# A change to a kernel

A Trainium2 kernel in raw Bass. Each change is traced through the code before it is run; then its result is given, and at the end why.

## The inputs

The reference program's inputs, by name, type and shape:

~~~text
x: float32 [32, 32, 256]
ctx_768: float32 [32, 257, 192]
L0_xattn_Wq: float32 [256, 1024]
L0_xattn_Wk: float32 [192, 1024]
L0_xattn_Wv: float32 [192, 1024]
L0_xattn_Wo: float32 [1024, 256]
L0_xattn_bo: float32 [256]
L0_attn_W_qkv: float32 [256, 768]
L0_attn_b_qkv: float32 [768]
L0_attn_W_out: float32 [256, 256]
L0_attn_b_out: float32 [256]
L0_attn_rel_bias: float32 [513, 16]
L0_ffn_w_gate: float32 [704, 256]
L0_ffn_w_up: float32 [704, 256]
L0_ffn_w_down: float32 [256, 704]
L1_xattn_Wq: float32 [256, 256]
L1_xattn_bq: float32 [256]
L1_xattn_Wk: float32 [192, 256]
L1_xattn_bk: float32 [256]
L1_xattn_Wv: float32 [192, 256]
L1_xattn_bv: float32 [256]
L1_xattn_Wo: float32 [256, 256]
L1_xattn_bo: float32 [256]
L1_attn_Wq: float32 [256, 256]
L1_attn_Wk: float32 [256, 256]
L1_attn_Wv: float32 [256, 256]
L1_attn_gamma: float32 [1]
L1_ffn_W: float32 [256, 256]
L1_ffn_b: float32 [256]
L1_ffn_V_r: float32 [256, 32]
L1_ffn_C: float32 [256, 32]
L2_xattn_w_q: float32 [256, 1024]
L2_xattn_w_k: float32 [192, 1024]
L2_xattn_w_v: float32 [192, 1024]
L2_xattn_w_o: float32 [1024, 256]
L2_xattn_b_o: float32 [256]
L2_attn_key_w: float32 [256, 256]
L2_attn_key_b: float32 [256]
L2_attn_vq_w: float32 [512, 256]
L2_attn_out_w: float32 [256, 256]
L2_attn_out_b: float32 [256]
L2_ffn_gate_w: float32 [256, 8]
L2_ffn_gate_b: float32 [8]
L2_ffn_w1: float32 [8, 256, 1024]
L2_ffn_b1: float32 [8, 1024]
L2_ffn_w2: float32 [8, 1024, 256]
L2_ffn_b2: float32 [8, 256]
L3_xattn_ln1_g: float32 [256]
L3_xattn_ln1_b: float32 [256]
L3_xattn_ln2_g: float32 [192]
L3_xattn_ln2_b: float32 [192]
L3_xattn_Wq: float32 [256, 256]
L3_xattn_bq: float32 [256]
L3_xattn_Wk: float32 [192, 256]
L3_xattn_bk: float32 [256]
L3_xattn_Wv: float32 [192, 256]
L3_xattn_bv: float32 [256]
L3_xattn_Wo: float32 [256, 256]
L3_xattn_bo: float32 [256]
L3_attn_Wq: float32 [256, 256]
L3_attn_bq: float32 [256]
L3_attn_Wk: float32 [256, 256]
L3_attn_bk: float32 [256]
L3_attn_Wv: float32 [256, 256]
L3_attn_bv: float32 [256]
L3_attn_Wo: float32 [256, 256]
L3_attn_bo: float32 [256]
L3_ffn_Wg: float32 [256, 8]
L3_ffn_bg: float32 [8]
L3_ffn_W1: float32 [8, 256, 1024]
L3_ffn_b1: float32 [8, 1024]
L3_ffn_W2: float32 [8, 1024, 256]
L3_ffn_b2: float32 [8, 256]
~~~

## The kernel

This version passes the check below. Parts that the changes do not touch are left out, as marked.

~~~python
from contextlib import ExitStack
import numpy as np
import concourse.bass as bass
from concourse import mybir
ALU = mybir.AluOpType
ACT = mybir.ActivationFunctionType
F32 = mybir.dt.float32
F32R = mybir.dt.float32r
U32 = mybir.dt.uint32
BF16 = mybir.dt.bfloat16
F16 = mybir.dt.float16
AX = mybir.AxisListType
P = 128
BATCH, SEQ, D = 32, 32, 256
TOKENS = BATCH * SEQ
TILES = TOKENS // P
PER_TILE = P // SEQ
CD = D // P
HALF = 512
# ... lines 20 to 29 left out
        self.xnT = ctx.enter_context(nc.sbuf_tensor("xnT", [P, CD, TOKENS], F32))
        self.ident = ctx.enter_context(nc.sbuf_tensor("ident", [P, P], F32))
# ... lines 32 to 35 left out
        self.banks = ctx.enter_context(nc.psum_tensor("banks", [P, 8, 512], F32))
        self.bank = [self.banks[:, i, :] for i in range(8)]
    def keep_busy(self, n, bank):
        same = self.ident[:, :].bitcast(BF16)
        for _ in range(n):
            self.nc.tensor.matmul(self.bank[bank][:, 0:2 * P], same[:, 0:P], same[:, 0:2 * P], start=True, stop=True)
# ... lines 42 to 45 left out
        self.core, self.ctx, self.name, self.sems = core, ctx, name, []
        ctx.callback(self.end)
    def end(self):
        core, nc = self.core, self.core.nc
# ... lines 50 to 52 left out
        core.resting = [nc.alloc_semaphore(f"{self.name}_rests{k}", num=sem.num) for k, sem in enumerate(self.sems)]
    def sb(self, name, shape, dt=F32):
        return self.ctx.enter_context(self.core.nc.sbuf_tensor(f"{self.name}_{name}", shape, dt))
    def sem(self, name):
        self.sems.append(self.core.nc.alloc_semaphore(f"{self.name}_{name}"))
        return self.sems[-1]
class Chain:
    def __init__(self, eng, sem, start=0):
        self.eng, self.sem, self.n, self.start = eng, sem, 0, start
# ... lines 62 to 67 left out
    def __init__(self, st, twice=False, shared=False, first=False):
        self.core, self.twice, self.first = st.core, twice, first
# ... lines 70 to 141 left out
        core = self.core
# ... lines 143 to 156 left out
    def act(self, act, group=None):
        core = self.core
        if self.by_act and not group:
            self.act_tiles(act)
        for g in range(TILES // 4) if group is None else [group]:
            act.wait_ge(self.turned, g + 1)
            for c in range(CD):
                core.nc.scalar.copy(core.xnT[:, c, g * HALF:(g + 1) * HALF],
                                    core.bank[2 * g + c][:, :]).then_inc(self.xnT_ready, 1)
def stage_low_rank(core):
    nc, d = core.nc, core.dram
    LOADS = 4
    with ExitStack() as ctx:
        st = Stage(core, ctx, "lowrank")
        ln = Norm(st, shared=True)
# ... lines 172 to 177 left out
        loaded = st.sem("loaded")
# ... lines 179 to 181 left out
        y_done = st.sem("y_done")
        x_done = st.sem("x_done")
# ... lines 184 to 233 left out
    PIECES, RING, FIRST, STEPS = 12, 3, 10, 8
    def __init__(self, core, ctx):
        self.core = core
# ... lines 237 to 240 left out
        self.loaded = ctx.enter_context(core.nc.semaphore("fp4_w_loaded"))
# ... lines 242 to 252 left out
        self.core, self.KV = core, core.dram["ctx_768"].shape[1]
# ... lines 254 to 259 left out
def stage_wide_attention(core, name, wq, wk, wv, wo, bo, first, cn=None, qw=None):
# ... lines 261 to 273 left out
    EXP, NORM, TURN, PV, OUT = 1, 2, 3, 6, 6
    SPLIT = 10
    PIECES = 4
    FOLD = (4, 10, 12, 14)
# ... lines 278 to 280 left out
    with ExitStack() as ctx:
        st = Stage(core, ctx, name)
        ln = Norm(st, shared=True, first=first)
        wq_s = st.sb("wq", [P, CD, INNER])
        wo_s = st.sb("wo", [P, QCH, D])
        bo_s = st.sb("bo", [P, D])
        wk_s = st.sb("wk", [P, QCH, 2 * P])
# ... lines 288 to 295 left out
        qT = st.sb("qT", [P, QCH, P])
# ... lines 297 to 299 left out
        probs = st.sb("probs", [P, RING, KV])
        probsT = [st.sb(f"probsT_{n}", [P, PAIRS, 2, 2, P], F32R) for n in ("hi", "lo")]
        psum = st.sb("psum", [P, RING])
        rsum = st.sb("rsum", [P, RING])
        oT = [st.sb(f"oT{n}", [P, GROUPS * GROUP, PER_TILE, SEQ]) for n in (1, 2)]
        aT = st.sb("aT", [P, QCH, P])
        if cn:
            KCH = cn.KCH
# ... lines 308 to 330 left out
        bo_loaded, bo_added = st.sem("bo_loaded"), st.sem("bo_added")
# ... lines 332 to 339 left out
        qk_hi_ready, qk_ready = st.sem("qk_hi_ready"), st.sem("qk_ready")
        scores_done, negmax_ready = st.sem("scores_done"), st.sem("negmax_ready")
        probs_ready, rsum_ready, norm_ready = st.sem("probs_ready"), st.sem("rsum_ready"), st.sem("norm_ready")
        turned = st.sem("turned")
        probsT_hi_ready, probsT_ready = st.sem("probsT_hi_ready"), st.sem("probsT_ready")
        pv_done, oT_ready = st.sem("pv_done"), st.sem("oT_ready")
        aT_ready, x_done = st.sem("aT_ready"), st.sem("x_done")
        banks = [b[:, :] for b in core.bank]
# ... lines 348 to 595 left out
            def values(j, part):
                m = part // 2
                if part == 0:
                    pe.wait_ge(wv_loaded, 48)
                    pe.wait_ge(oT_ready, (j + 1) * UNITS)
                    if j:
                        pe.wait_ge(x_done, j)
                elif part == 2:
                    pe.wait_ge(aT_ready, j * 2 + 1)
                for k in range(part % 2 * 2, part % 2 * 2 + 2):
                    for v, o in [(wv1, oT[0]), (wv2, oT[1])]:
                        for c in range(2):
                            h = (m * QM + k) * 2 + c
                            mm = nc.tensor.matmul(M2[c * HD:(c + 1) * HD, k * P:(k + 1) * P], v[:, h * HD:(h + 1) * HD],
                                                  o[:, group_of(h // 8 * 2, h % 2) * GROUP + h % 8 // 2],
                                                  start=(v is wv1), stop=(v is wv2), tile_position=(0, c * HD))
                if part % 2:
                    mm.then_inc(m2_filled, 1)
# ... lines 614 to 683 left out
            def values(j, m):
                act.wait_ge(m2_filled, j * 3 + m + 1)
                nc.scalar.copy(aT[:, m * QM:(m + 1) * QM, :].rearrange("p k n -> p (k n)"), M2).then_inc(aT_ready, 1)
# ... lines 687 to 847 left out
def stage_clipped_attention(core, name, wq, wk, wv, wo, bo, bq, bk, bv, clamp):
    nc, d = core.nc, core.dram
    HEADS, GROUP, HD = 16, 4, 16
    KV, CTX = d["ctx_768"].shape[1:]
    C2 = CTX - P
    KE = KV + 1
    HPC = P // HD
    STRIP = 32
    SHARE = STRIP // HD
    SCALE = HD ** -0.5
    GROUPS = HEADS // GROUP
    UNITS = PER_TILE * GROUPS
    ALL = TILES * UNITS
    RING, PAIRS = 4, 3
    EXP, NORM, TURN, PV, OUT = 1, 2, 4, 6, 6
    Q_STEP, Q_TAKE, Q_SPLIT, BLOCKS_AT = 1, 2, 3, 4
    VALUES, TAKE, PROJECT, ADD = (6, 8), (7, 9), 10, 11
    BLOCKS, FIRST = PER_TILE * CD * 2, CD
    with ExitStack() as ctx:
        st = Stage(core, ctx, name)
        ln = Norm(st)
        wq_s = st.sb("wq", [P, CD, D])
        wo_s = st.sb("wo", [P, CD, D])
        bo_s = st.sb("bo", [P, D])
        wk_s = st.sb("wk", [P, 2, D])
# ... lines 873 to 876 left out
        own = st.sb("own", [P, HPC])
# ... lines 878 to 881 left out
        kT = st.sb("kT", [P, 2, CD, 2, KE], F32R)
# ... lines 883 to 887 left out
        probs = st.sb("probs", [P, RING, KV])
        probsT = [st.sb(f"probsT_{n}", [P, PAIRS, 2, 2, P], F32R) for n in ("hi", "lo")]
        psum = st.sb("psum", [P, RING])
        rsum = st.sb("rsum", [P, RING])
        oT = [st.sb(f"oT{n}", [P, HEADS, PER_TILE, SEQ]) for n in (1, 2)]
# ... lines 893 to 896 left out
        bo_loaded, bo_added = st.sem("bo_loaded"), st.sem("bo_added")
# ... lines 898 to 904 left out
        scores_done, clamp_done, negmax_ready = st.sem("scores_done"), st.sem("clamp_done"), st.sem("negmax_ready")
        probs_ready, rsum_ready, norm_ready = st.sem("probs_ready"), st.sem("rsum_ready"), st.sem("norm_ready")
        turned = st.sem("turned")
        probsT_hi_ready, probsT_ready = st.sem("probsT_hi_ready"), st.sem("probsT_ready")
        pv_done, oT_ready = st.sem("pv_done"), st.sem("oT_ready")
        aT_ready, x_done = st.sem("aT_ready"), st.sem("x_done")
        banks = [b[:, :] for b in core.bank]
# ... lines 912 to 917 left out
        def spread_queries(eng, j, i):
# ... lines 919 to 921 left out
            to = q_blocks[:, j % 2, c, part, b].rearrange("p (h q) -> p h q", q=SEQ)
# ... lines 923 to 993 left out
        def _(pe):
# ... lines 995 to 1057 left out
            def values(j, m):
                if m == 0:
                    pe.wait_ge(wv_loaded, 64)
                    pe.wait_ge(oT_ready, (j + 1) * UNITS)
                    if j:
                        pe.wait_ge(x_done, j)
                else:
                    pe.wait_ge(aT_ready, j * 2 + 1)
                for i in range(SHARE):
                    for v, o in [(wv1, oT[0]), (wv2, oT[1])]:
                        for c in range(0, P, STRIP):
                            h = m * HPC + c // HD + i
                            mm = nc.tensor.matmul(M2[c:c + STRIP, 0:P], v[:, h, :], o[:, h, :, :], start=(i == 0 and v is wv1),
                                                  stop=(i == SHARE - 1 and v is wv2), tile_position=(0, c))
                mm.then_inc(m2_filled, 1)
# ... lines 1073 to 1104 left out
        def _(act):
            def queries(j):
# ... lines 1107 to 1111 left out
                for c in range(CD):
                    nc.scalar.activation(qs[:, j % 2, c, :], QB[:, c * P:(c + 1) * P], ACT.Identity, bias=bq_now[:, c:c + 1],
                                         scale=SCALE).then_inc(qs_ready, 1)
# ... lines 1115 to 1129 left out
            def out(n):
# ... lines 1131 to 1136 left out
                for k in range(2):
                    nc.scalar.activation(oT[k][:, heads, b, :], by_head(OB[:, k * 2 * P:(k + 1) * 2 * P]), ACT.Identity,
                                         bias=last[:, k, j * PER_TILE + b:j * PER_TILE + b + 1]).then_inc(oT_ready, 1)
            def values(j, m):
                act.wait_ge(m2_filled, j * 3 + m + 1)
                nc.scalar.activation(aT[:, m, :], M2[:, 0:P], ACT.Identity, bias=bv_s[:, m:m + 1]).then_inc(aT_ready, 1)
# ... lines 1143 to 1230 left out
def stage_attn0(core, qw):
    nc, d = core.nc, core.dram
    HEADS, HD = 16, 16
    SCALE = HD ** -0.5
    PAIR = 2
    ROWS = PAIR * HD
    GROUPS = P // ROWS
    GW = GROUPS * HD
    RING, VRING = 4, 3
    SUM, TURN, VALUES, PV, WO, ADD = 1, 2, 1, 3, 4, 5
    with ExitStack() as ctx:
        st = Stage(core, ctx, "attn0")
        ln = Norm(st, shared=True)
# ... lines 1244 to 1249 left out
        qT = st.sb("qT", [P, CD, TOKENS])
# ... lines 1251 to 1255 left out
        probs = st.sb("probs", [P, RING, HEADS, SEQ])
        probsT = st.sb("probsT", [P, 2, GROUPS, P])
        rsum = st.sb("rsum", [P, 2, HEADS])
        psum = st.sb("psum", [P, 2, HEADS])
        oT = st.sb("oT", [P, 2, CD, P])
        w_loaded, b_loaded, loaded = st.sem("w_loaded"), st.sem("b_loaded"), st.sem("loaded")
        bk_ready, v_zero, bo_added = st.sem("bk_ready"), st.sem("v_zero"), st.sem("bo_added")
        k_done, q_done, k_ready, q_ready = st.sem("k_done"), st.sem("q_done"), st.sem("k_ready"), st.sem("q_ready")
        scores_done, rel_ready, max_ready, sub_ready = st.sem("scores_done"), st.sem("rel_ready"), st.sem("max_ready"), st.sem("sub_ready")
        probs_ready, psum_ready, rsum_ready, norm_ready = st.sem("probs_ready"), st.sem("psum_ready"), st.sem("rsum_ready"), st.sem("norm_ready")
        turned, probsT_ready = st.sem("turned"), st.sem("probsT_ready")
        v_done, v_ready = st.sem("v_done"), st.sem("v_ready")
        pv_done, oT_ready = st.sem("pv_done"), st.sem("oT_ready")
        y_done, x_done = st.sem("y_done"), st.sem("x_done")
        bank = core.bank
        TB, OB, VB, Y = bank[4:8]
# ... lines 1272 to 1312 left out
        def _(pe):
# ... lines 1314 to 1351 left out
            def values(t):
                if t:
                    pe.wait_ge(v_ready, t)
                for b in range(PER_TILE):
                    for k in range(CD):
                        for h in range(GROUPS):
                            half, i = divmod(h, PAIR)
                            of = w[:, k, 2 * D + half * P:2 * D + (half + 1) * P].rearrange("p (g i e) -> p i g e", i=PAIR, e=HD)[:, i]
                            mm = nc.tensor.matmul(VB[h * SEQ:(h + 1) * SEQ, b * GW:(b + 1) * GW], core.xnT[:, k, seq_of(t, b)], of,
                                                  start=(k == 0), stop=(k == CD - 1), tile_position=(0, h * SEQ))
                mm.then_inc(v_done, 1)
            def probs_values(t):
                pe.wait_ge(probsT_ready, t + 1)
                pe.wait_ge(v_ready, t + 1)
                if t:
                    pe.wait_ge(oT_ready, t)
                else:
                    pe.wait_ge(q_ready, 2 * CD)
                for c in range(CD):
                    for b in range(PER_TILE):
                        for k in range(2):
                            g = c * 2 + k
                            mm = nc.tensor.matmul(OB[k * GW:(k + 1) * GW, c * P + b * SEQ:c * P + (b + 1) * SEQ],
                                                  v_own[:, t % VRING, b, g].rearrange("p h e -> p (h e)"),
                                                  probsT[:, t % 2, g, b * SEQ:(b + 1) * SEQ], start=True, stop=True, tile_position=(0, k * GW))
                mm.then_inc(pv_done, 1)
            def project(t):
                pe.wait_ge(oT_ready, t + 1)
                if t:
                    pe.wait_ge(x_done, t)
                else:
                    pe.wait_ge(loaded, 64)
                for c in range(CD):
                    mm = nc.tensor.matmul(Y[:, 0:D], oT[:, t % 2, c, :], wo[:, c, :], start=(c == 0), stop=(c == CD - 1))
                mm.then_inc(y_done, 1)
# ... lines 1387 to 1394 left out
            for s in range(TILES + WO):
# ... lines 1396 to 1405 left out
                if 0 <= s - VALUES < TILES:
                    values(s - VALUES)
# ... lines 1408 to 1412 left out
        def _(act):
            def keys(n, c):
                act.wait_ge(k_done, n * CD + c + 1)
                for i in range(PAIR):
                    nc.scalar.activation(k_one[:, c, i, n * HALF:(n + 1) * HALF], KB, ACT.Identity, bias=bk[:, c, i:i + 1],
                                         scale=odd[:, i:i + 1]).then_inc(k_ready, 1)
            def probs_turned(t):
                act.wait_ge(turned, t + 1)
                if t >= 2:
                    act.wait_ge(pv_done, t - 1)
                nc.scalar.copy(probsT[:, t % 2, :, :].rearrange("p g n -> p (g n)"), TB).then_inc(probsT_ready, 1)
            def values(t):
                act.wait_ge(v_done, t + 1)
                if t >= VRING:
                    act.wait_ge(pv_done, t - VRING + 1)
                for h in range(GROUPS):
                    r = slice(h * SEQ, (h + 1) * SEQ)
                    done = nc.scalar.copy(v_own[r, t % VRING, :, :, h, :].rearrange("p b g e -> p (b g) e"),
                                          VB[r, 0:PER_TILE * GW].rearrange("p (n e) -> p n e", e=HD))
                done.then_inc(v_ready, 1)
            def exp(t):
                act.wait_ge(sub_ready, t + 1)
                if t >= RING:
                    act.wait_ge(turned, t - RING + 1)
                nc.scalar.activation(probs[:, t % RING], s_sub[:, t % 2], ACT.Exp).then_inc(probs_ready, 1)
            def out(t):
                act.wait_ge(pv_done, t + 1)
                if t >= 2:
                    act.wait_ge(y_done, t - 1)
                for c in range(CD):
                    done = nc.scalar.activation(oT[:, t % 2, c, :], OB[:, c * P:(c + 1) * P], ACT.Identity, bias=bv[:, c:c + 1])
                done.then_inc(oT_ready, 1)
# ... lines 1445 to 1450 left out
            for s in range(TILES + PV):
# ... lines 1452 to 1455 left out
                if 0 <= s - VALUES < TILES:
                    values(s - VALUES)
# ... lines 1458 to 1462 left out
        def _(dve):
            def queries(n, c):
                dve.wait_ge(q_done, n * CD + c + 1)
                nc.vector.tensor_scalar(qT[:, c, n * HALF:(n + 1) * HALF], QB, b_cols[:, c:c + 1], SCALE, ALU.add, ALU.mult).then_inc(q_ready, 1)
            def largest(t):
                z = t % 2
                dve.wait_ge(scores_done, t + 1)
                if t >= 2:
                    dve.wait_ge(sub_ready, t - 1)
# ... lines 1472 to 1475 left out
            def sums(t):
                z = t % 2
                dve.wait_ge(probs_ready, t + 1)
                if t >= 2:
                    dve.wait_ge(norm_ready, t - 1)
                nc.vector.tensor_reduce(psum[:, z], probs[:, t % RING], AX.X, ALU.add).then_inc(psum_ready, 1)
                dve.wait_ge(psum_ready, t + 1)
                nc.vector.reciprocal(rsum[:, z], psum[:, z]).then_inc(rsum_ready, 1)
            def add(t):
                dve.wait_ge(bo_added, t + 1)
                dve.wait_ge(y_done, t + 1)
                nc.vector.tensor_tensor(core.x[:, t, :], core.x[:, t, :], Y[:, 0:D], ALU.add).then_inc(x_done, 1)
            ln.dve(dve)
            dve.wait_ge(b_loaded, 32)
            for c in range(CD):
                queries(0, c)
            dve.wait_ge(loaded, 64)
            for s in range(TILES + ADD):
                if s < TILES:
                    largest(s)
                if 1 <= s <= CD:
                    queries(1, s - 1)
                if 0 <= s - SUM < TILES:
                    sums(s - SUM)
                if s >= ADD:
                    add(s - ADD)
def stage_one_head(core, name, wq, wk, wv, wo, b_qkv, bo, gamma, ew=None):
    nc, d = core.nc, core.dram
    soft_theta = gamma is None
# ... lines 1505 to 1513 stand in the diff
        probs = st.sb("probs", [P, TILES, SEQ])
        psum = st.sb("psum", [P, TILES])
        rsum = st.sb("rsum", [P, TILES])
# ... lines 1517 to 1522 stand in the diff
        probs_ready = st.sem("probs_ready")
        probsT_zero = st.sem("probsT_zero")
        probsT_ready = st.sem("probsT_ready")
        pv_done = st.sem("pv_done")
        x_done = st.sem("x_done")
# ... lines 1528 to 1668 stand in the diff
            nc.vector.tensor_tensor(sub[:, :, :], logits, smax[:, :].unsqueeze(2).broadcast_to([P, TILES, SEQ]),
                                    ALU.subtract).then_inc(sub_ready, 1)
            dve.wait_ge(probs_ready, 1)
            dve.wait_ge(probsT_zero, 1)
            for b in range(PER_TILE):
                r = slice(b * SEQ, (b + 1) * SEQ)
                last = nc.vector.transpose(probsT[r, :, r], probs[r, :, :])
# ... lines 1676 to 1707 stand in the diff
    SIXTH = 1.0 / 6.0
    BELOW = 1.0 - 2.0 ** -24
    TOP = 2.0 ** 22
    def __init__(self, st, n):
        self.nc, blocks = st.core.nc, n // self.BLOCK
        self.amax, self.rscale = st.sb("fp4_amax", [P, blocks]), st.sb("fp4_rscale", [P, blocks])
        self.scale = st.sb("fp4_scale", [P, 2, blocks])
        self.mag, self.top = st.sb("fp4_mag", [P, n]), st.sb("fp4_top", [P, n])
        self.q = st.sb("fp4_q", [P, 2, n], BF16)
        self.mag_ready, self.q_ready = st.sem("fp4_mag_ready"), st.sem("fp4_q_ready")
        self.q_signed, self.done = st.sem("fp4_q_signed"), st.sem("fp4_done")
    def by_block(self, a):
        return a.rearrange("p (k i) -> p k i", i=self.BLOCK)
    def wide(self, a, n):
        return a[:, 0:n // self.BLOCK].unsqueeze(2).broadcast_to([P, n // self.BLOCK, self.BLOCK])
    def dve(self, dve, step, src, size, size_ready, k, n):
        nc, blocks = self.nc, n // self.BLOCK
        mag, top, q = self.mag[:, 0:n], self.top[:, 0:n], self.q[:, k % 2, 0:n]
        scale = self.scale[:, k % 2, 0:blocks]
        step(nc.vector.tensor_reduce(self.amax[:, 0:blocks], self.by_block(src), AX.X, ALU.max, apply_absolute_value=True))
        if k >= 2:
            dve.wait_ge(self.done, k - 1)
        step(nc.vector.tensor_scalar(scale, self.amax[:, 0:blocks], self.SIXTH, 1e-12, ALU.mult, ALU.max))
        step(nc.vector.reciprocal(self.rscale[:, 0:blocks], scale))
# ... lines 1732 to 1738 left out
    def pool(self, pool, out, sign, sign_ready, k, n):
# ... lines 1740 to 1744 left out
        nc.gpsimd.tensor_tensor(self.by_block(out), self.by_block(q), self.wide(self.scale[:, k % 2], n), ALU.mult).then_inc(self.done, 1)
def stage_fp4_ffn(core, qw):
# ... lines 1747 to 1756 left out
    with ExitStack() as ctx:
        st = Stage(core, ctx, "fp4")
        ln = Norm(st)
# ... lines 1760 to 1763 left out
        xqT = st.sb("xqT", [P, CD, TOKENS])
# ... lines 1765 to 1772 left out
        y_done, x_done = st.sem("y_done"), st.sem("x_done")
        steps = st.sem("dve_steps")
        bank = [b[:, :] for b in core.bank]
# ... lines 1776 to 1807 left out
        def _(pe):
            def turn_x(k):
                pe.wait_ge(fp4.done, X_AT[k] + 1)
                if k:
                    pe.wait_ge(turned_ready, WJOBS + k)
                for c in range(CD):
                    for z in range(2):
                        mm = nc.tensor.transpose(XT[:, (c * 2 + z) * P:(c * 2 + z + 1) * P], core.xn[:, 2 * k + z, c * P:(c + 1) * P], core.ident[:, :])
# ... lines 1816 to 1832 left out
            def down(t):
                pe.wait_ge(hT_ready, 2 * (t + 1))
                if t >= 2:
                    pe.wait_ge(x_done, t - 1)
# ... lines 1837 to 1841 left out
                mm.then_inc(y_done, 1)
            def turn_h(t):
                pe.wait_ge(fp4.done, h_at(t) + 1)
                if t:
                    pe.wait_ge(hT_ready, 2 * t)
                for k in range(FCH):
                    mm = nc.tensor.transpose(HT[k // 4][0:rows_of(k), (k % 4) * P:(k % 4 + 1) * P], hq[:, t % 2, k * P:k * P + rows_of(k)],
                                             core.ident[:, :])
# ... lines 1850 to 1949 left out
def stage_scan(core, cw, xw):
    nc, d = core.nc, core.dram
    HD = 16
    HALVES = CD * 2
# ... lines 1954 to 1956 left out
    BIT = OWN // BITS * STEP
    SLOTS = 3
    RING = 4
    LAG = 3
    EVICT, QSUM, OUT = 4, 6, (8, 10, 12, 14)
    with ExitStack() as ctx:
        st = Stage(core, ctx, "scan")
        ln = Norm(st, shared=True)
# ... lines 1965 to 1975 left out
        qT = st.sb("qT", [P, HALVES, HALF])
        own_v = st.sb("own_v", [P, 2, HALF])
        state = st.sb("state", [P, RING, OWN, STEP])
        product = st.sb("product", [P, RING, HALF])
        spread = product[:, :, :].rearrange("p r (e m) -> p (r e) m", m=P)
        hT = st.sb("hT", [P, CD, TOKENS])
        w_loaded, spread_loaded, loaded = st.sem("w_loaded"), st.sem("spread_loaded"), st.sem("loaded")
        unread = st.sb("unread", [P, 1])
        bo_added = st.sem("bo_added")
# ... lines 1985 to 1994 left out
        y_done, x_done = st.sem("y_done"), st.sem("x_done")
        bank = [b[:, :] for b in core.bank]
        SPREAD, SUM = [bank[0:2], bank[2:4], bank[4:6]], bank[6:8]
# ... lines 1998 to 2036 left out
        def _(pe):
# ... lines 2038 to 2050 left out
            def spread_out(k):
# ... lines 2052 to 2056 left out
                for g in range(BITS):
                    now, to = slice(g * BIT, (g + 1) * BIT), SPREAD[k % SLOTS][g][:, 0:BIT]
# ... lines 2059 to 2169 left out
        self.core, self.E, self.wg_dram, self.bg_dram, self.logits = st.core, experts, wg, bg, logits[:, 0:TILES * experts]
# ... lines 2171 to 2173 left out
        self.of, self.left, self.equal = st.sb("gate_of", full), st.sb("gate_left", full), st.sb("gate_equal", full)
# ... lines 2175 to 2183 left out
        self.loaded, self.const_ready = st.sem("gate_loaded"), st.sem("gate_const_ready")
# ... lines 2185 to 2198 left out
        core, nc, E = self.core, self.core.nc, self.E
# ... lines 2200 to 2218 left out
    def act(self, act):
        act.wait_ge(self.gap_ready, 1)
        self.core.nc.scalar.activation(self.second[:, :], self.gap[:, :], ACT.Exp).then_inc(self.exp_ready, 1)
# ... lines 2222 to 2230 left out
        for k, left in enumerate([self.of, self.left]):
# ... lines 2232 to 2251 left out
    def __init__(self, core, outer, name, experts, spare, sums=None):
        nc = core.nc
        self.core, self.E, self.SPARE = core, experts, spare
# ... lines 2255 to 2264 left out
        core = self.core
# ... lines 2266 to 2272 left out
class CapacityWeights:
# ... lines 2274 to 2276 left out
        self.core, self.d = core, d
# ... lines 2278 to 2283 left out
        self.loaded = [outer.enter_context(nc.semaphore(f"moecap_w_loaded{e}")) for e in range(self.E)]
    def rest(self, st):
# ... lines 2286 to 2300 left out
def stage_moe_capacity(core, cw):
    nc, d = core.nc, core.dram
    E, FF, FCH, CAPACITY, rows = cw.E, cw.FF, cw.FCH, cw.CAPACITY, cw.rows
    TOP, PARTS, XS, YS = 2, 2, 3, 2
    HC = CAPACITY // PARTS
    BLOCKS, PICKS = E * PARTS, TOP * TILES
    with ExitStack() as ctx:
        st = Stage(core, ctx, "moecap")
        cw.rest(st)
        ln = Norm(st)
        bank = [b[:, :] for b in core.bank]
        UP, XT, YT, YO = bank[0:4], bank[4], bank[5], bank[6]
# ... lines 2313 to 2321 left out
        ranks, part, own = st.sb("ranks", [P, PICKS]), st.sb("part", [P, PICKS]), st.sb("own", [P, PICKS])
# ... lines 2323 to 2332 left out
        loaded = st.sem("loaded")
# ... lines 2334 to 2539 left out
        self.core, self.d = core, d
# ... lines 2541 to 2546 left out
        self.loaded = ctx.enter_context(nc.semaphore("moe_w_loaded"))
# ... lines 2548 to 2552 left out
def stage_moe(core, ew):
# ... lines 2554 to 2557 left out
    HF = FCH // 2
    PICKS, MOST = TOP * TILES, TOKENS // P
    with ExitStack() as ctx:
        st = Stage(core, ctx, "moe")
        ln = Norm(st)
        bank = [b[:, :] for b in core.bank]
# ... lines 2564 to 2575 left out
        part, own, begins = st.sb("part", [P, PICKS]), st.sb("own", [P, PICKS]), st.sb("begins", [P, PICKS])
# ... lines 2577 to 2592 left out
        loaded = st.sem("loaded")
# ... lines 2594 to 2800 left out
class ShortWeights:
    PARTS = 17
    def __init__(self, core, ctx):
        self.core = core
        self.CTX = CTX = core.dram["ctx_768"].shape[2]
        self.AUG, self.C2 = CTX + 2, CTX - P
        sb = lambda name, shape: ctx.enter_context(core.nc.sbuf_tensor(f"xattn3_{name}", shape, F32))
        self.wq, self.wo, self.wkT = sb("wq", [P, CD, D]), sb("wo", [P, CD, D]), sb("wkT", [P, CD, self.AUG])
# ... lines 2809 to 2814 left out
        self.loaded = ctx.enter_context(core.nc.semaphore("xattn3_loaded"))
# ... lines 2816 to 2837 left out
def stage_xattn3(core, cn, xw):
    nc, d = core.nc, core.dram
    KV, CTX = d["ctx_768"].shape[1:]
    KCH = cn.KCH
    C1, C2, AUG = P, CTX - P, CTX + 2
    K2 = AUG - C1
    RING, PAIRS = 3, TILES // 2
    SCALE = D ** -0.5
    with ExitStack() as ctx:
        st = Stage(core, ctx, "xattn3")
        ln = Norm(st, twice=True)
        wq, wo, wkT, wk1, wk2, wv1, wv2 = xw.wq, xw.wo, xw.wkT, xw.wk1, xw.wk2, xw.wv1, xw.wv2
# ... lines 2850 to 2854 left out
        xT, qT = st.sb("xT", [P, CD, TOKENS]), st.sb("qT", [P, CD, TOKENS])
        qk1, qk2 = st.sb("qk1", [P, TOKENS]), st.sb("qk2", [K2, TOKENS])
        scaled = st.sb("scaled", [P, 2, KV])
        probs = st.sb("probs", [P, 2, KV])
        negmax, rsum, shift = st.sb("negmax", [P, 2]), st.sb("rsum", [P, 2]), st.sb("shift", [P, 2])
# ... lines 2860 to 2877 left out
        SB, TB, OT, OB, A, Y = bank[0:2], bank[2], bank[3], bank[4:6], bank[6], bank[7]
# ... lines 2879 to 2994 left out
            def values(n):
                pe.wait_ge(oT_ready, 4 * (n + 1))
                if n:
                    pe.wait_ge(aT_ready, 2 * n)
                else:
                    pe.wait_ge(qk_ready, 4)
                for j in range(CD):
                    out = A[:, j * 2 * P:(j + 1) * 2 * P]
                    nc.tensor.matmul(out, wv1[:, j * P:(j + 1) * P], oT1[:, n % 2].rearrange("p t n -> p (t n)"), start=True, stop=False)
                    mm = nc.tensor.matmul(out, wv2[:, j * P:(j + 1) * P], oT2[:, n % 2].rearrange("p t n -> p (t n)"), start=False, stop=True)
                mm.then_inc(a_done, 1)
# ... lines 3006 to 3073 left out
            def values(n):
                act.wait_ge(a_done, n + 1)
                if n >= 2:
                    act.wait_ge(y_done, n - 1)
                for j in range(CD):
                    nc.scalar.activation(aT[:, n % 2, j, :], A[:, j * 2 * P:(j + 1) * 2 * P], ACT.Identity, bias=bv[:, j:j + 1]).then_inc(aT_ready, 1)
# ... lines 3080 to 3254 left out
~~~

## The check

Each version is built for the chip and then run in the instruction-level simulator with its race detector on. The run must end, and the outputs must be finite and agree with the reference within bounds. A version can fail by a data race, a semaphore race, a deadlock, NaN or inf, wrong values, a read of memory that it has not written, or a refusal by the build. The simulator fills memory that was never written with NaN and refuses most reads of bytes that still belong to an earlier tile.

## Change 1, to the kernel above

~~~diff
--- before.py
+++ after.py
@@ -1505,9 +1505,9 @@
     with ExitStack() as ctx:
         st = Stage(core, ctx, name)
         ln = Norm(st, shared=True)
-        w = st.sb("w", [P, CD, 3 * D])
-        qT = st.sb("qT", [P, CD, TOKENS])
-        kT = st.sb("kT", [P, CD, TOKENS])
+        wq_s, wk_s, wv_s = [st.sb(n, [P, CD, D]) for n in ("wq", "wk", "wv")]
+        qk = st.sb("qk", [P, CD, D])
+        tT = st.sb("tT", [P, CD, TOKENS])
         v = core.xn if soft_theta else st.sb("v", [P, TILES, D])
         sub = st.sb("sub", [P, TILES, SEQ])
         smax = st.sb("smax", [P, TILES])
@@ -1517,6 +1517,7 @@
         probsT = st.sb("probsT", [P, TILES, P])
         loaded = st.sem("loaded")
         qk_done, qk_ready = st.sem("qk_done"), st.sem("qk_ready")
+        t_done, t_ready = st.sem("t_done"), st.sem("t_ready")
         v_done, v_ready = st.sem("v_done"), st.sem("v_ready")
         scores_done = st.sem("scores_done")
         sub_ready = st.sem("sub_ready")
@@ -1528,141 +1529,171 @@
         steps = st.sem("dve_steps")
         if soft_theta:
             wo_s, bo_s, b_s = st.sb("wo", [P, CD, D]), st.sb("bo", [P, D]), st.sb("b", [P, 3 * CD])
+            bq_wide, bv_wide = st.sb("bq_wide", [P, CD, P]), st.sb("bv_wide", [P, CD, P])
+            vo, key_b, query_b = st.sb("vo", [P, CD, D]), st.sb("key_b", [P, CD]), st.sb("query_b", [P, CD, SEQ])
+            both_b, half_b, out_b = st.sb("both_b", [P, 1]), st.sb("half_b", [P, 1]), st.sb("out_b", [P, D])
             th_half, th_full = st.sb("th_half", [P, TILES * SEQ]), st.sb("th_full", [P, TILES * SEQ])
             relu, theta = st.sb("relu", [P, TILES * SEQ]), st.sb("theta", [P, TILES * SEQ])
-            o, oT = st.sb("o", [P, 2, D]), st.sb("oT", [P, 2, CD, P])
-            tanh_ready, o_ready, o_turned = st.sem("tanh_ready"), st.sem("o_ready"), st.sem("o_turned")
-            oT_ready, y_done, bo_added = st.sem("oT_ready"), st.sem("y_done"), st.sem("bo_added")
+            wide_ready, folded, fold_ready = st.sem("wide_ready"), st.sem("folded"), st.sem("fold_ready")
+            vo_done, vo_ready, out_b_ready = st.sem("vo_done"), st.sem("vo_ready"), st.sem("out_b_ready")
+            relu_ready, tanh_ready, bo_added = st.sem("relu_ready"), st.sem("tanh_ready"), st.sem("bo_added")
             LOADS = 8
         else:
+            vo = wv_s
             gamma_s, x_plus, rgamma = st.sb("gamma", [P, 1]), st.sb("x_plus", [P, TILES, D]), st.sb("rgamma", [P, TILES])
             x_plus_ready = st.sem("x_plus_ready")
             LOADS = 4
-        bank = [b[:, :] for b in core.bank]
-        S = bank[0][:, 0:TILES * SEQ]
+        bank = core.bank
+        QK, VO, FOLD, OUT = bank[4], bank[5], bank[6][:, 0:2 * CD + 1], bank[6][:, D:2 * D]
+        S = bank[7][:, 0:TILES * SEQ]
         block = ctx.enter_context(nc.Block())
         @block.sync
         def _(sp):
-            for n, m in enumerate([wq, wk, wv]):
-                sp.dma_start(w[:, :, n * D:(n + 1) * D], m.rearrange("(c p) n -> p c n", p=P)).then_inc(loaded, 16)
+            for to, m in [(wq_s, wq), (wk_s, wk)]:
+                sp.dma_start(to[:, :, :], m.rearrange("(c p) n -> p c n", p=P)).then_inc(loaded, 16)
+            if soft_theta:
+                for n in range(3):
+                    sp.dma_start(b_s[:, n * CD:(n + 1) * CD], b_qkv[n]).then_inc(loaded, 16)
+            sp.dma_start(wv_s[:, :, :], wv.rearrange("(c p) n -> p c n", p=P)).then_inc(loaded, 16)
             if soft_theta:
                 sp.dma_start(wo_s[:, :, :], wo.rearrange("(c p) n -> p c n", p=P)).then_inc(loaded, 16)
                 sp.dma_start(bo_s[:, :], bo.partition_broadcast(P)).then_inc(loaded, 16)
-                for n in range(3):
-                    sp.dma_start(b_s[:, n * CD:(n + 1) * CD], b_qkv[n]).then_inc(loaded, 16)
                 ew.sp(sp)
             else:
                 sp.dma_start(gamma_s[:, :], gamma.partition_broadcast(P)).then_inc(loaded, 16)
         @block.gpsimd
         def _(pool):
             ln.pool(pool)
+            if soft_theta:
+                pool.wait_ge(loaded, 16 * LOADS)
+                for to, at in ((bq_wide, 0), (bv_wide, 2 * CD)):
+                    nc.gpsimd.tensor_copy(to[:, :, :], b_s[:, at:at + CD].unsqueeze(2).broadcast_to([P, CD, P])).then_inc(wide_ready, 1)
             nc.gpsimd.memset(probsT[:, :, :], 0.0).then_inc(probsT_zero, 1)
             ln.all_ready(pool)
             if soft_theta:
-                pool.wait_ge(loaded, 16 * LOADS)
+                pool.wait_ge(out_b_ready, 1)
                 for t in range(TILES):
-                    nc.gpsimd.tensor_tensor(core.x[:, t, :], core.x[:, t, :], bo_s[:, :], ALU.add).then_inc(bo_added, 1)
+                    nc.gpsimd.tensor_tensor(core.x[:, t, :], core.x[:, t, :], out_b[:, :], ALU.add).then_inc(bo_added, 1)
             else:
                 nc.gpsimd.tensor_tensor(x_plus[:, :, :], core.x[:, :, :], core.xn[:, :, :], ALU.add).then_inc(x_plus_ready, 1)
         @block.tensor
         def _(pe):
+            def product(out, left, right):
+                for c in range(CD):
+                    for k in range(CD):
+                        mm = nc.tensor.matmul(out[:, c * D:(c + 1) * D], left[:, k, c * P:(c + 1) * P], right[:, k, :],
+                                              start=(k == 0), stop=(k == CD - 1))
+                return mm
+            def fold_biases():
+                pe.wait_ge(wide_ready, 2)
+                for c in range(CD):
+                    for k in range(CD):
+                        nc.tensor.matmul(FOLD[:, c:c + 1], wk_s[:, k, c * P:(c + 1) * P], b_s[:, k:k + 1], start=(k == 0), stop=(k == CD - 1))
+                for c in range(CD):
+                    for k in range(CD):
+                        nc.tensor.matmul(FOLD[:, CD + c:CD + c + 1], wq_s[:, k, c * P:(c + 1) * P], b_s[:, CD + k:CD + k + 1],
+                                         start=(k == 0), stop=(k == CD - 1))
+                for k in range(CD):
+                    nc.tensor.matmul(FOLD[:, 2 * CD:2 * CD + 1], bq_wide[:, k, :], b_s[:, CD + k:CD + k + 1], start=(k == 0), stop=(k == CD - 1))
+                for k in range(CD):
+                    mm = nc.tensor.matmul(OUT, bv_wide[:, k, :], wo_s[:, k, :], start=(k == 0), stop=(k == CD - 1))
+                mm.then_inc(folded, 1)
             ln.warm(pe, 7)
+            pe.wait_ge(loaded, 16 * LOADS)
+            product(QK, wq_s, wk_s).then_inc(qk_done, 1)
             ln.pe(pe)
-            pe.wait_ge(loaded, 16 * LOADS)
+            if soft_theta:
+                fold_biases()
+                product(VO, wv_s, wo_s).then_inc(vo_done, 1)
+            pe.wait_ge(qk_ready, 1)
             for n in range(2):
                 pe.wait_ge(ln.xnT_ready, CD * (n + 1))
-                for f in range(4):
-                    k = 4 * n + f
-                    if k >= 2:
-                        pe.wait_ge(qk_ready, k - 1)
+                for f in range(CD):
                     for c in range(CD):
-                        mm = nc.tensor.matmul(bank[4 + k % 2], w[:, c, f * P:(f + 1) * P], core.xnT[:, c, n * HALF:(n + 1) * HALF],
+                        mm = nc.tensor.matmul(bank[2 * n + f], qk[:, c, f * P:(f + 1) * P], core.xnT[:, c, n * HALF:(n + 1) * HALF],
                                               start=(c == 0), stop=(c == CD - 1))
-                    mm.then_inc(qk_done, 1)
-                    if k >= 2:
-                        pe.wait_ge(v_ready, k - 1)
-                    out = bank[6 + k % 2][:, 0:D]
-                    for c in range(CD):
-                        mm = nc.tensor.matmul(out, core.xnT[:, c, k * P:(k + 1) * P], w[:, c, 2 * D:3 * D], start=(c == 0),
-                                              stop=(c == CD - 1))
-                    mm.then_inc(v_done, 1)
-            pe.wait_ge(qk_ready, 8)
-            pe.wait_ge(v_ready, 8)
+                    mm.then_inc(t_done, 1)
             for t in range(TILES):
+                if t % 4 == 0:
+                    pe.wait_ge(t_ready, CD * (t // 4 + 1))
+                for b in range(PER_TILE):
+                    own = slice(t * P + b * SEQ, t * P + (b + 1) * SEQ)
+                    parts = [(tT[:, c, own], core.xnT[:, c, own]) for c in range(CD)]
+                    if soft_theta:
+                        if t == 0 and b == 0:
+                            pe.wait_ge(fold_ready, 3)
+                        parts += [(core.xnT[:, c, own], query_b[:, c, :]) for c in range(CD)]
+                    for k, (left, right) in enumerate(parts):
+                        mm = nc.tensor.matmul(S[b * SEQ:(b + 1) * SEQ, t * SEQ:(t + 1) * SEQ], left, right, start=(k == 0),
+                                              stop=(k == len(parts) - 1), tile_position=(0, b * SEQ))
+            mm.then_inc(scores_done, 1)
+            if soft_theta:
+                pe.wait_ge(vo_ready, 1)
+            for t in range(TILES):
+                if t >= 2:
+                    pe.wait_ge(v_ready, t - 1)
                 for c in range(CD):
-                    for b in range(PER_TILE):
-                        own = slice(t * P + b * SEQ, t * P + (b + 1) * SEQ)
-                        mm = nc.tensor.matmul(S[b * SEQ:(b + 1) * SEQ, t * SEQ:(t + 1) * SEQ], qT[:, c, own], kT[:, c, own],
-                                              start=(c == 0), stop=(c == CD - 1), tile_position=(0, b * SEQ))
-            mm.then_inc(scores_done, 1)
-            core.keep_busy(38 if soft_theta else 20, 5)
+                    mm = nc.tensor.matmul(bank[4 + t % 2][:, 0:D], core.xnT[:, c, t * P:(t + 1) * P], vo[:, c, :], start=(c == 0),
+                                          stop=(c == CD - 1))
+                mm.then_inc(v_done, 1)
             pe.wait_ge(probsT_ready, 1)
-            for s in range(TILES + (2 if soft_theta else 0)):
-                if s < TILES:
-                    t = s
-                    if t >= 2:
-                        pe.wait_ge(o_ready if soft_theta else x_done, t - 1)
-                    nc.tensor.matmul(bank[2 + t % 2][:, 0:D], probsT[:, t, :], v[:, t, :], start=True, stop=True).then_inc(pv_done, 1)
-                if soft_theta and 1 <= s <= TILES:
-                    t = s - 1
-                    pe.wait_ge(o_ready, t + 1)
-                    if t >= 2:
-                        pe.wait_ge(oT_ready, t - 1)
-                    for c in range(CD):
-                        mm = nc.tensor.transpose(bank[4 + t % 2][:, c * P:(c + 1) * P], o[:, t % 2, c * P:(c + 1) * P], core.ident[:, :])
-                    mm.then_inc(o_turned, 1)
-                if soft_theta and s >= 2:
-                    t = s - 2
-                    pe.wait_ge(oT_ready, t + 1)
-                    if t >= 2:
-                        pe.wait_ge(x_done, t - 1)
-                    y = bank[6 + t % 2][:, 0:D]
-                    for c in range(CD):
-                        mm = nc.tensor.matmul(y, oT[:, t % 2, c, :], wo_s[:, c, :], start=(c == 0), stop=(c == CD - 1))
-                    mm.then_inc(y_done, 1)
+            for t in range(TILES):
+                pe.wait_ge(v_ready, t + 1)
+                if t >= 2:
+                    pe.wait_ge(x_done, t - 1)
+                nc.tensor.matmul(bank[t % 2][:, 0:D], probsT[:, t, :], v[:, t, :], start=True, stop=True).then_inc(pv_done, 1)
         @block.scalar
         def _(act):
-            ln.act(act)
+            def values(t):
+                act.wait_ge(v_done, t + 1)
+                nc.scalar.copy(v[:, t, :], bank[4 + t % 2][:, 0:D]).then_inc(v_ready, 1)
+            ln.act(act, 0)
+            act.wait_ge(qk_done, 1)
+            nc.scalar.copy(qk[:, :, :].rearrange("p c n -> p (c n)"), QK).then_inc(qk_ready, 1)
+            ln.act(act, 1)
+            if soft_theta:
+                act.wait_ge(vo_done, 1)
+                nc.scalar.copy(vo[:, :, :].rearrange("p c n -> p (c n)"), VO).then_inc(vo_ready, 1)
+                act.wait_ge(fold_ready, 4)
+                act.wait_ge(relu_ready, 1)
+                nc.scalar.activation(th_half[:, :], S, ACT.Tanh, bias=half_b[:, 0:1], scale=0.5).then_inc(tanh_ready, 1)
+                nc.scalar.activation(th_full[:, :], S, ACT.Tanh, bias=both_b[:, 0:1]).then_inc(tanh_ready, 1)
+            FIRST = 2 if soft_theta else 1
             for t in range(TILES):
-                act.wait_ge(v_done, t + 1)
-                nc.scalar.copy(v[:, t, :], bank[6 + t % 2][:, 0:D]).then_inc(v_ready, 1)
-            if soft_theta:
-                act.wait_ge(loaded, 16 * LOADS)
-                act.wait_ge(scores_done, 1)
-                nc.scalar.activation(th_half[:, :], S, ACT.Tanh, scale=0.5).then_inc(tanh_ready, 1)
-                nc.scalar.activation(th_full[:, :], S, ACT.Tanh).then_inc(tanh_ready, 1)
-            act.wait_ge(sub_ready, 1)
-            nc.scalar.activation(probs[:, :, :], sub[:, :, :], ACT.Exp).then_inc(probs_ready, 1)
-            if soft_theta:
-                for t in range(TILES):
-                    act.wait_ge(o_turned, t + 1)
-                    if t >= 2:
-                        act.wait_ge(y_done, t - 1)
-                    for c in range(CD):
-                        done = nc.scalar.activation(oT[:, t % 2, c, :], bank[4 + t % 2][:, c * P:(c + 1) * P], ACT.Identity,
-                                                    bias=b_s[:, 2 * CD + c:2 * CD + c + 1])
-                    done.then_inc(oT_ready, 1)
+                if t == FIRST:
+                    act.wait_ge(sub_ready, 1)
+                    nc.scalar.activation(probs[:, :, :], sub[:, :, :], ACT.Exp).then_inc(probs_ready, 1)
+                values(t)
         @block.vector
         def _(dve):
             ln.dve(dve)
             step = Chain(dve, steps)
-            dve.wait_ge(loaded, 16 * LOADS)
-            for k in range(8):
-                n, f = divmod(k, 4)
-                dve.wait_ge(qk_done, k + 1)
-                to = [qT, kT][f // 2][:, f % 2, n * HALF:(n + 1) * HALF]
+            if soft_theta:
+                dve.wait_ge(folded, 1)
+                nc.vector.tensor_copy(key_b[:, :], FOLD[:, 0:CD]).then_inc(fold_ready, 1)
+                nc.vector.tensor_copy(query_b[:, :, :], FOLD[:, CD:2 * CD].unsqueeze(2).broadcast_to([P, CD, SEQ])).then_inc(fold_ready, 1)
+                nc.vector.tensor_copy(both_b[:, :], FOLD[:, 2 * CD:2 * CD + 1]).then_inc(fold_ready, 1)
+                nc.vector.tensor_scalar(half_b[:, :], FOLD[:, 2 * CD:2 * CD + 1], 0.5, None, ALU.mult).then_inc(fold_ready, 1)
+                nc.vector.tensor_tensor(out_b[:, :], bo_s[:, :], OUT, ALU.add).then_inc(out_b_ready, 1)
+                dve.wait_ge(fold_ready, 4)
+            for k in range(2 * CD):
+                n, f = divmod(k, CD)
+                dve.wait_ge(t_done, k + 1)
+                to = tT[:, f, n * HALF:(n + 1) * HALF]
                 if soft_theta:
-                    nc.vector.tensor_scalar(to, bank[4 + k % 2], b_s[:, f:f + 1], None, ALU.add).then_inc(qk_ready, 1)
+                    nc.vector.tensor_scalar(to, bank[k], key_b[:, f:f + 1], None, ALU.add).then_inc(t_ready, 1)
                 else:
-                    nc.vector.tensor_copy(to, bank[4 + k % 2]).then_inc(qk_ready, 1)
+                    nc.vector.tensor_copy(to, bank[k]).then_inc(t_ready, 1)
             dve.wait_ge(scores_done, 1)
             logits = S
             if soft_theta:
+                nc.vector.tensor_scalar(relu[:, :], S, both_b[:, 0:1], 0.0, ALU.add, ALU.max).then_inc(relu_ready, 1)
+                dve.wait_ge(relu_ready, 1)
+                dve.wait_ge(tanh_ready, 1)
+                step(nc.vector.tensor_scalar(theta[:, :], th_half[:, :], 0.1, 0.6, ALU.mult, ALU.add))
+                step(nc.vector.scalar_tensor_tensor(theta[:, :], relu[:, :], 0.1, theta[:, :], ALU.mult, ALU.add))
                 dve.wait_ge(tanh_ready, 2)
-                step(nc.vector.tensor_scalar(relu[:, :], S, 0.0, 0.1, ALU.max, ALU.mult))
-                step(nc.vector.tensor_scalar(theta[:, :], th_half[:, :], 0.1, 0.6, ALU.mult, ALU.add))
                 step(nc.vector.scalar_tensor_tensor(theta[:, :], th_full[:, :], 0.15, theta[:, :], ALU.mult, ALU.add))
-                step(nc.vector.tensor_tensor(theta[:, :], theta[:, :], relu[:, :], ALU.add))
                 logits = theta[:, :]
             logits = logits.rearrange("p (t k) -> p t k", t=TILES)
             step(nc.vector.tensor_reduce(smax[:, :], logits, AX.X, ALU.max))
@@ -1676,32 +1707,23 @@
             last.then_inc(probsT_ready, 1)
             step(nc.vector.tensor_reduce(psum[:, :], probs[:, :, :], AX.X, ALU.add))
             step(nc.vector.reciprocal(rsum[:, :], psum[:, :]))
-            if not soft_theta:
+            if soft_theta:
+                factor, rest = rsum, core.x
+                dve.wait_ge(bo_added, TILES)
+            else:
                 step(nc.vector.tensor_scalar(rgamma[:, :], rsum[:, :], gamma_s[:, 0:1], None, ALU.mult))
+                factor, rest = rgamma, x_plus
                 dve.wait_ge(x_plus_ready, 1)
-                for t in range(TILES):
-                    dve.wait_ge(pv_done, t + 1)
-                    nc.vector.scalar_tensor_tensor(core.x[:, t, :], bank[2 + t % 2][:, 0:D], rgamma[:, t:t + 1], x_plus[:, t, :],
-                                                   ALU.mult, ALU.add).then_inc(x_done, 1)
-                return
-            dve.wait_ge(bo_added, TILES)
-            for s in range(TILES + 2):
-                if s < TILES:
-                    t = s
-                    dve.wait_ge(pv_done, t + 1)
-                    if t >= 2:
-                        dve.wait_ge(o_turned, t - 1)
-                    nc.vector.tensor_scalar(o[:, t % 2], bank[2 + t % 2][:, 0:D], rsum[:, t:t + 1], None, ALU.mult).then_inc(o_ready, 1)
-                if s >= 2:
-                    t = s - 2
-                    dve.wait_ge(y_done, t + 1)
-                    nc.vector.tensor_tensor(core.x[:, t, :], core.x[:, t, :], bank[6 + t % 2][:, 0:D], ALU.add).then_inc(x_done, 1)
+            for t in range(TILES):
+                dve.wait_ge(pv_done, t + 1)
+                nc.vector.scalar_tensor_tensor(core.x[:, t, :], bank[t % 2][:, 0:D], factor[:, t:t + 1], rest[:, t, :],
+                                               ALU.mult, ALU.add).then_inc(x_done, 1)
 def stage_attn1(core):
     d = core.dram
-    stage_one_head(core, "attn1", d["L1_attn_Wk_T"], d["L1_attn_Wq_T"], d["L1_attn_Wv_T"], None, None, None, d["L1_attn_gamma"])
+    stage_one_head(core, "attn1", d["L1_attn_Wk"], d["L1_attn_Wq"], d["L1_attn_Wv_T"], None, None, None, d["L1_attn_gamma"])
 def stage_attn3(core, ew):
     d = core.dram
-    stage_one_head(core, "attn3", d["L3_attn_Wq_T"], d["L3_attn_Wk_T"], d["L3_attn_Wv_T"], d["L3_attn_Wo_T"],
+    stage_one_head(core, "attn3", d["L3_attn_Wq"], d["L3_attn_Wk"], d["L3_attn_Wv"], d["L3_attn_Wo_T"],
                    (d["L3_attn_bq_cols"], d["L3_attn_bk_cols"], d["L3_attn_bv_cols"]), d["L3_attn_bo"], None, ew)
 class Fp4:
     BLOCK = 16
~~~

### Trace

Step 1. Hunks in order.
- Allocations: `w`, `qT`, `kT` become `wq_s`, `wk_s`, `wv_s` [128,2,256], `qk` and `tT`.
- Semaphores: `t_done` and `t_ready` are added.
- Soft path: `bq_wide`, `bv_wide`, `vo`, `key_b`, `query_b`, `both_b`, `half_b`, `out_b` and their semaphores are added; `o`, `oT` and four semaphores go.
- PSUM: QK is bank 4, VO bank 5, FOLD and OUT bank 6, S moves from bank 0 to bank 7.
- Sync: the loads are reordered.
- Pool: widened biases; `out_b` is added to `core.x` instead of `bo_s`.
- PE: weight products, bias folds, t, scores, values, PV; the final transposes and projection go.
- ACT: `ln.act` is split in two with the qk copy between, then the vo copy, tanh, and values with exp among them.
- DVE: fold copies, four t evictions, a new theta chain, one final loop.
- Callers pass untransposed weights.

Step 2. Loads. Soft: wq, wk, three biases, wv, wo, bo make 8, and `LOADS = 8`. Otherwise wq, wk, wv, gamma make 4, and `LOADS = 4`. Waits are for the full total, 128 or 64, so no partial DMA count is relied upon.

Step 3. Is SBUF tighter? Common buffers go from 6144+8192+8192 to 6144+2048+8192 bytes. Soft drops 4096 and adds 1024+1024+2048+256+1024 plus a few small ones. The total shrinks. Semaphores rise by nine and fall by four in the soft path, small against the 256 on the core, of which some are reserved, though the stage's full list and its recycling are partly left out.

Step 4. Algebra of the product. `product(QK, wq_s, wk_s)` gives QK[i,j] = sum over e of Wq[e,i]·Wk[e,j] with untransposed weights. Then `qk[:, c, f * P:(f + 1) * P]` against xnT gives tT[j,token] = sum_i QK[i,j] x_i. The score is tT(a)·x(b), that is q(a)·k(b), with the row being the query as before. attn1 swapped Wk and Wq before and still swaps them. Its `vo = wv_s` holds `Wv_T`, as x·Wv_T needs. attn3 passes `Wv`, so VO[i,n] = sum_e Wv[e,i]·WoT[e,n]. Whether the untransposed names exist in `core.dram` is in left-out lines.

Step 5. Biases. FOLD columns 0:2 hold Wk^T bq, added per partition j through `key_b[:, f:f + 1]`. Columns 2:4 hold Wq^T bk; xnT(a) against the broadcast `query_b` adds x(a)·Wq^T bk to all 32 columns. Column 4 is bq·bk on all partitions, because `bq_wide` repeats bq over 128 columns. Tanh at half scale takes `half_b` = 0.5·both_b, correct. Relu takes `both_b` before the max. Theta becomes 0.6 + 0.1·th_half + 0.1·relu + 0.15·th_full, equal to the old form. OUT is bv·Wo; softmax rows sum to 1 after `rsum`, so adding it once to x is right.

Step 6. Do accumulation groups in bank 6 destroy each other? The Trainium skill's PSUM page says a start clears the written bits of the whole bank in its quadrants, not the data. Each column's two matmuls run back to back, and every finished group is only read afterwards. Column 0's data survives the clear by column 1. OUT occupies columns 256:512, disjoint. In bank 7 each (t,b) group runs its 2 or 4 parts consecutively in quadrant b, also unharmed.

Step 7. Group argument. `ln.act(act, 0)`: `not group` is true for 0, so `act_tiles` runs if due, and the loop is [0]. `ln.act(act, 1)` skips `act_tiles` and handles banks 2 and 3. Both run exactly once. Between them ACT waits `qk_done` 1, which PE issues before `ln.pe`, so PE cannot be waiting on ACT there.

Step 8. Banks 0 to 3. t for n=0 writes banks 0 and 1 after xnT_ready 2; n=1 writes 2 and 3 after 4. DVE evicts bank k at `t_done` k+1. PE then waits `t_ready` 2 at t=0 and 4 at t=4. PV writes banks 0 and 1 afterwards, so those evictions are over. PV t=2 waits x_done 1, t=7 waits 6: the right reader of each bank.

Step 9. Banks 4 and 5. The QK copy ends at `qk_ready` 1, awaited before t. The VO copy ends at `vo_ready` 1, awaited before values. Values t=0 uses 4, t=1 uses 5, t=2 waits v_ready 1, t=7 waits 6. In the non-soft path bank 5 is untouched before t=1. Whether `ln.pe` itself writes bank 4 is in left-out lines; the printed Norm lines use banks 0 to 3.

Step 10. Bank 7: can DVE and ACT read S together? PE finishes with `scores_done`. DVE computes relu from S, then signals `relu_ready`; ACT waits for that before both tanh reads. DVE's later chain reads only `th_half`, `relu`, `th_full` and `theta`. In attn1 only DVE reads S. Serialised in both cases. Bank 6 is read by DVE alone, after `folded`, and PE never returns to it.

Step 11. Missing direct load waits on DVE. `bo_s` is read after `folded`, and `gamma_s` after `t_done`; PE waited for the full `loaded` before the matmuls behind both. The order is transitive but complete. `key_b` and `both_b` as pointer scalars follow `dve.wait_ge(fold_ready, 4)`. PE's wait for 3 covers `query_b`, the second increment of one in-order engine. ACT's `half_b` waits for 4.

Step 12. Deadlock, soft. Pool waits loads, then writes the wide biases; PE folds at wide_ready 2; DVE after `ln.dve` takes `folded`. ACT copies vo, then waits fold_ready and relu_ready. PE reaches scores needing only xnT, qk, t_ready and fold_ready 3. DVE relu, ACT tanh, then values(0) and values(1) release PE's v_ready waits; at t=2 ACT waits `sub_ready`, which needs only tanh. PE may pause at t=3 for v_ready 2, already given; at t=4 it waits for values(2), after exp. DVE needs no later v to reach `sub_ready`. Non-soft with FIRST = 1: DVE needs only scores. Both close.

Step 13. `v = core.xn` in soft: ACT overwrites it after `v_done`, which follows all PE transposes in `ln.pe`; Pool's xn read exists only in the other path. PV t waits v_ready t+1. Pool's x addition follows `ln.all_ready` and out_b_ready; DVE waits bo_added 8 before touching `core.x`.

Step 14. Operand legality. Pool's copies use SBUF only. `tensor_tensor` into `out_b` and the final `scalar_tensor_tensor` have one PSUM tensor each. Outputs are at most 512 fp32 columns. `step` receives an instruction already emitted, so its wait must follow it; `rsum` and `rgamma` are then complete before use, though the Chain body is left out.

Step 15. Weighing. No fault follows from the printed lines. Residual risks are the hidden DRAM names, Norm's unseen bank use, and rounding through folded weights. The riskiest new access is ACT's tanh read of bank 7 next to DVE's relu, closed by `act.wait_ge(relu_ready, 1)`. The forecast is a pass.

Verdict before the run: it passes the check (chance of passing: 85 in 100).

### Result

The version passed the check. It also gave the right result on a Trainium2 chip.

## Why change 1 passed

A near version failed with a data race:

~~~text
PsumBankConflict: PSUM bank conflict (core 0): Activation READ(banks) and the earlier DVE READ(banks) both use PSUM bank 7, partitions 0-31, and nothing orders them: the earlier instruction is DVE instruction #2764 and engine Activation is only synchronized with DVE instructions through #2763.
[cut]
~~~

From that version to this one:

~~~diff
--- before.py
+++ after.py
@@ -1537,5 +1537,5 @@
             wide_ready, folded, fold_ready = st.sem("wide_ready"), st.sem("folded"), st.sem("fold_ready")
             vo_done, vo_ready, out_b_ready = st.sem("vo_done"), st.sem("vo_ready"), st.sem("out_b_ready")
-            tanh_ready, bo_added = st.sem("tanh_ready"), st.sem("bo_added")
+            relu_ready, tanh_ready, bo_added = st.sem("relu_ready"), st.sem("tanh_ready"), st.sem("bo_added")
             LOADS = 8
         else:
@@ -1656,5 +1656,5 @@
                 nc.scalar.copy(vo[:, :, :].rearrange("p c n -> p (c n)"), VO).then_inc(vo_ready, 1)
                 act.wait_ge(fold_ready, 4)
-                act.wait_ge(scores_done, 1)
+                act.wait_ge(relu_ready, 1)
                 nc.scalar.activation(th_half[:, :], S, ACT.Tanh, bias=half_b[:, 0:1], scale=0.5).then_inc(tanh_ready, 1)
                 nc.scalar.activation(th_full[:, :], S, ACT.Tanh, bias=both_b[:, 0:1]).then_inc(tanh_ready, 1)
@@ -1688,5 +1688,6 @@
             logits = S
             if soft_theta:
-                step(nc.vector.tensor_scalar(relu[:, :], S, both_b[:, 0:1], 0.0, ALU.add, ALU.max))
+                nc.vector.tensor_scalar(relu[:, :], S, both_b[:, 0:1], 0.0, ALU.add, ALU.max).then_inc(relu_ready, 1)
+                dve.wait_ge(relu_ready, 1)
                 dve.wait_ge(tanh_ready, 1)
                 step(nc.vector.tensor_scalar(theta[:, :], th_half[:, :], 0.1, 0.6, ALU.mult, ALU.add))
~~~

The weakest place is `S` in bank 7 on the attn3 path, which two engines read. DVE computes `relu` from it, while ACT computes `th_half` and `th_full`. The Trainium skill's PSUM page says two engines may not access one bank and quadrant at once, reads against reads included. That rule decides the case, and the message reports a breach of it.

In the near version ACT's last wait before the tanh reads, after `act.wait_ge(fold_ready, 4)`, was `act.wait_ge(scores_done, 1)`, the same event that released DVE. The `relu` read and the first tanh could therefore run together. The message names an Activation read and DVE instruction #2764 on bank 7, partitions 0-31, with Activation synchronized only through #2763. The pair is likely the first tanh and `relu`; the message does not name the lines.

Here the `relu` instruction itself carries `.then_inc(relu_ready, 1)`, and ACT holds both tanh reads behind `act.wait_ge(relu_ready, 1)`. DVE starts on `relu` after `scores_done`, so ACT is also ordered behind PE's writes. Afterwards DVE works on `theta`, `relu`, `th_half` and `th_full`, all in SBUF. The wait closes no cycle, because `relu` needs `both_b` and the scores but no tanh result. In attn1 only DVE reads `S`.

The trace in hindsight. The forecast was right. Step 10 decided it: it asked whether DVE and ACT can read bank 7 together and closed that with `relu_ready`. Step 12 showed that the added wait closes no cycle, and step 15 named this access as the riskiest. Steps 3, 4, 9 and 14 left doubts on unprinted lines: the full semaphore list, the names of the untransposed weights in `core.dram`, the banks used by Norm, and the body of `Chain`. The pass settles these for this build and simulator run, and the right result on a chip agrees with it. Step 15's doubt about rounding through the folded weights is settled for the tested inputs.

To carry over. When a change makes a second engine read a PSUM tile directly, check that one engine's wait follows the other engine's read of that bank and quadrant, and not merely the matmul that filled it.
